# A change to a kernel

A Trainium2 kernel in raw Bass. Each change is traced through the code before it is run; then its result is given, and at the end why.

## The inputs

From the reference program:

~~~python
kernel_name = 'mk_perceiver_d2_seqx_r4_c8f04e'
~~~

The reference program's inputs, by name, type and shape:

~~~text
x: float32 [2, 256, 256]
ctx_1024: float32 [2, 4096, 256]
mask_1x1xSxS2_ik0: int32 [1, 1, 256, 4096]
L0_attn_W_DQ: float32 [256, 32]
L0_attn_b_DQ: float32 [32]
L0_attn_W_UQ: float32 [32, 1024]
L0_attn_b_UQ: float32 [1024]
L0_attn_W_DKV: float32 [256, 32]
L0_attn_b_DKV: float32 [32]
L0_attn_W_UK: float32 [32, 1024]
L0_attn_b_UK: float32 [1024]
L0_attn_W_UV: float32 [32, 1024]
L0_attn_b_UV: float32 [1024]
L0_attn_W_QR: float32 [32, 256]
L0_attn_b_QR: float32 [256]
L0_attn_W_KR: float32 [256, 32]
L0_attn_b_KR: float32 [32]
L0_attn_W_O: float32 [1024, 256]
L0_attn_b_O: float32 [256]
L0_ffn_gate_w: float32 [8, 256]
L0_ffn_we_gate: float32 [8, 256, 688]
L0_ffn_we_up: float32 [8, 256, 688]
L0_ffn_we_down: float32 [8, 688, 256]
L0_ffn_sw_gate: float32 [256, 688]
L0_ffn_sw_up: float32 [256, 688]
L0_ffn_sw_down: float32 [688, 256]
L1_xattn_w_out: float32 [256, 256]
L1_xattn_b_out: float32 [256]
L1_attn_Wq: float32 [256, 256]
L1_attn_bq: float32 [256]
L1_attn_Wk: float32 [256, 256]
L1_attn_bk: float32 [256]
L1_attn_Wv: float32 [256, 256]
L1_attn_bv: float32 [256]
L1_ffn_sim_matrix: float32 [256, 16]
L1_ffn_gates: float32 [16]
L1_ffn_q_proj: float32 [16, 256, 64]
L1_ffn_k_proj: float32 [16, 256, 64]
L1_ffn_v_proj: float32 [16, 256, 64]
L1_ffn_o_proj: float32 [16, 64, 256]
~~~

## The kernel

This version passes the check below. Parts that the changes do not touch are left out, as marked.

~~~python
from contextlib import ExitStack
import numpy as np
import concourse.bass as bass
from concourse import mybir
ALU = mybir.AluOpType
ACT = mybir.ActivationFunctionType
AX = mybir.AxisListType
F32 = mybir.dt.float32
BF16 = mybir.dt.bfloat16
I32 = mybir.dt.int32
P = 128
B, S, D = 2, 256, 256
T = B * S
TT = T // P
DC = D // P
CTX = 4096
QT = S // P
CH = 512
NCH = B * CTX // CH
SLOTS1 = 4
TURNS1 = NCH // SLOTS1
TPB = TURNS1 // B
H2, DK, DCQ, DR = 8, 128, 32, 32
UNITS2 = H2 * B
E3, F3, TOP = 8, 688, 2
FT = (F3 + P - 1) // P
FLAST = F3 - (FT - 1) * P
H4, DH4 = 16, 16
# ... lines 29 to 40 stand in the diff
NF = D // 2 + 1
E6, HD6 = 16, 64
# ... lines 43 to 54 left out
        self.t, self.at = tensor, 0
    def take(self, shape, dt=F32, parts=(0, P), at=None):
        if at is not None:
            self.at = at
        size = 2 if dt == BF16 else 4
        n = int(np.prod(shape)) * size
        n = (n + 3) // 4 * 4
        v = self.t[parts[0]:parts[1], self.at // 4:(self.at + n) // 4]
        self.at += n
        assert self.at <= self.t.shape[1] * 4, (self.at, self.t.shape)
        if dt != F32:
            v = v.bitcast(dt)
        if len(shape) == 1:
            return v
        names = "abcd"[:len(shape)]
        return v.rearrange(f"p ({' '.join(names)}) -> p {' '.join(names)}",
                           **dict(zip(names[1:], shape[1:])))
class Link:
    def __init__(self, eng, sem):
        self.eng, self.sem, self.base, self.k = eng, sem, 0, 0
# ... lines 75 to 78 left out
    def loop(self, i, per):
        self.start, self.per = self.base + self.k, per
        self.base, self.k = self.start + i * per, 0
    def end(self, turns):
        assert self.k == self.per, (self.k, self.per)
        self.base, self.k = self.start + turns * self.per, 0
def build(nc, a, out):
    ctx = ExitStack()
    with ctx:
        def sb(name, shape, dt=F32):
            return ctx.enter_context(nc.sbuf_tensor(name, shape, dt))
        def sem(name):
            return ctx.enter_context(nc.semaphore(name))
        keys_dram = nc.dram_tensor("keys_split", (3, B * D, CTX), BF16, kind="Internal").ap()
        bank = ctx.enter_context(nc.psum_tensor("bank", [P, 8, 512], F32))
        x = sb("x", [P, TT, D])
        xn = sb("xn", [P, TT, D])
        xnT = sb("xnT", [P, DC, T])
        ident = sb("ident", [P, P])
        identb = sb("identb", [P, P], BF16)
# ... lines 99 to 115 left out
        weight = sb("weight", [P, TT, 16])
        small = sb("small", [P, 8])
        square6 = sb("square6", [P, TT + E6])
        root6 = sb("root6", [P, TT + E6])
        half = sb("half", [P, TT + E6])
        woutT = sb("woutT", [P, DC, D])
        A1 = Arena(sb("region1", [P, 16384]))
        A2 = Arena(sb("region2", [P, 12288]))
        A3 = Arena(sb("region3", [P, 16384]))
        ctx_in = [A2.take([4, D], at=0 if s == 0 else None) for s in range(SLOTS1)]
        ctxT = [A2.take([DC, CH]) for s in range(2)]
        geluT = [A2.take([2, S]) for s in range(2)]
        split = [A2.take([3, DC, CH], BF16) for s in range(2)]
        rest = [A2.take([DC, CH]) for s in range(2)]
# ... lines 130 to 135 stand in the diff
        bv2 = A1.take([H2 * DK])
        bo2 = A1.take([D])
        wdown = A1.take([DC, 96])
        downT = A1.take([T])
        qT2 = [A1.take([T]) for s in range(2)]
        kT2 = [A1.take([T]) for s in range(2)]
        wo2 = A3.take([H2, D], at=32768)
        qrT2 = [A3.take([T]) for s in range(2)]
        p2 = [A3.take([QT, S]) for s in range(2)]
        pT2 = [A3.take([2, S]) for s in range(2)]
        sm2 = [A3.take([5, QT]) for s in range(2)]
        w3 = []
        A2.at = 0
        for s in range(2):
            w3.append((A2.take([DC, F3]), A2.take([DC, F3]), A2.take([FT, D])))
        silu = [A2.take([T]) for s in range(2)]
        hid = [A2.take([T]) for s in range(2)]
        ctx_nat = A1.take([KT4, B * D], at=0)
        qT4 = A3.take([U4, S], BF16, at=32768)
        slab = [A3.take([CTX], BF16), A3.take([CTX], BF16), A2.take([CTX], BF16, at=0), A2.take([CTX], BF16)]
        vaug = [A2.take([KT4, 32]) for s in range(2)]
# ... lines 157 to 173 stand in the diff
        dft = A3.take([DC, 2 * NF])
        idft = A3.take([DC, D])
        idft_ny = A3.take([D])
        fold = A3.take([3, DC, 2 * NF])
        brow = A3.take([3, 2 * NF])
        spec = A3.take([3, TT, 2 * NF])
        mag = A3.take([TT, 2 * NF])
        magr = A3.take([3, TT, NF])
        z5 = A3.take([TT, 2 * NF])
        t5 = A3.take([TT, 2 * NF])
        o5T = A3.take([DC, T])
        o5n = A3.take([T])
        w6 = A1.take([DC, E6, QKV], at=0)
# ... lines 187 to 202 left out
        in_x, in_const, in_mask = sem("in_x"), sem("in_const"), sem("in_mask")
        dve_link, pool_link, act_link = sem("dve_link"), sem("pool_link"), sem("act_link")
        setup, identb_ready = sem("setup"), sem("identb_ready")
        ln_var, ln_rstd, xn_ready, xnT_psum, xnT_ready = (
            sem("ln_var"), sem("ln_rstd"), sem("xn_ready"), sem("xnT_psum"), sem("xnT_ready"))
        mask_ready, maskT_psum, maskT_ready = sem("mask_ready"), sem("maskT_psum"), sem("maskT_ready")
# ... lines 209 to 222 left out
        logit3_psum, slab_ones, o4_unit = sem("logit3_psum"), sem("slab_ones"), sem("o4_unit")
# ... lines 224 to 227 left out
        y3_psum, y3_added = sem("y3_psum"), sem("y3_added")
        in_ctx, in_wout = sem("in_ctx"), sem("in_wout")
# ... lines 230 to 235 stand in the diff
        pv_psum, pv_copied, oT_psum, oT_used = (
            sem("pv_psum"), sem("pv_copied"), sem("oT_psum"), sem("oT_used"))
# ... lines 238 to 256 left out
        def bf16_bank(n):
            return bank[:, n, :].bitcast(BF16)
# ... lines 259 to 261 left out
        def _(sp):
# ... lines 263 to 272 left out
            sp.dma_start(mask_raw, a["mask_1x1xSxS2_ik0"].rearrange("a b (t p) k -> p (a b t) k", p=P))\
              .then_inc(in_mask, 16)
# ... lines 275 to 293 left out
            sp.dma_start(wout[:, :, :], a["L1_xattn_w_out"].rearrange("(c p) n -> p c n", p=P)).then_inc(in_wout, 16)
            with sp.Fori(0, TURNS1 - 1) as i:
                for s in range(SLOTS1):
                    sp.wait_ge(out1_pair, 2 * SLOTS1 * i + 2 * s + 2)
                    load_chunk(s, SLOTS1 * i + s + SLOTS1)
            sp.wait_ge(mask_ready, QT)
            sp.dma_start(wo2, a["L0_attn_W_O"].rearrange("(h p) n -> p h n", p=P)).then_inc(in_wo2, 16)
            def load_expert(s, gate, upw, down):
                g, u, d = w3[s]
                sp.dma_start(g, gate.rearrange("(c p) n -> p c n", p=P)).then_inc(in_w3[s], 16)
                sp.dma_start(u, upw.rearrange("(c p) n -> p c n", p=P)).then_inc(in_w3[s], 16)
# ... lines 305 to 307 left out
            def routed(e):
                return [a[n][bass.ds(e, 1)].rearrange("o a b -> (o a) b")
# ... lines 310 to 312 left out
            sp.wait_ge(x_added1, TURNS1 + 1)
            load_expert(0, a["L0_ffn_sw_gate"], a["L0_ffn_sw_up"], a["L0_ffn_sw_down"])
            load_expert(1, *routed(0))
            sp.wait_ge(xn_ready, 3)
# ... lines 317 to 319 left out
            def load_slab(s, u):
                for n, part in enumerate(K_PARTS):
                    sp.dma_start(slab[s][n * DH4:(n + 1) * DH4, :],
                                 keys_dram[part, bass.ds(u * DH4, DH4), :]).then_inc(slab_loaded[s], 16)
# ... lines 324 to 332 left out
            sp.wait_ge(xn_ready, 4)
# ... lines 334 to 336 left out
            with sp.Fori(0, U4 // RING - 1) as i:
                for s in range(RING):
                    sp.wait_ge(score4, GROUPS * RING * i + GROUPS * (s + 1))
                    load_slab(s, RING * i + s + RING)
            sp.wait_ge(v_ready, U4)
            sp.dma_start(sim6, a["L1_ffn_sim_matrix"].rearrange("(c p) e -> p c e", p=P)).then_inc(in_gate6, 16)
            sp.dma_start(gates6, a["L1_ffn_gates"].partition_broadcast(P)).then_inc(in_gate6, 16)
            sp.wait_ge(score4, GROUPS * U4)
            sp.wait_ge(max_taken, MAXES * U4)
# ... lines 346 to 362 left out
        def _(pool):
            link = Link(pool, pool_link)
            nc.gpsimd.memset(minus_half[:, :], -0.5).then_inc(setup, 1)
            nc.gpsimd.memset(half[:, :], 0.5).then_inc(setup, 1)
# ... lines 367 to 370 left out
                nc.gpsimd.tensor_tensor(out=rstd[:, :], in0=var_eps[:, :], in1=minus_half[:, :], op=ALU.pow)\
                  .then_inc(ln_rstd, 1)
# ... lines 373 to 382 stand in the diff
                        pool.wait_ge(low_ready, b * (NCH // B) + 2 * j + s + 1)
                        for part in range(3):
                            pool.dma_start(
                                keys_dram[part, bass.ds(b * D, D), bass.ds((2 * j + s) * CH, CH)]
                                .rearrange("(c p) f -> p c f", p=P),
                                split[s][:, part, :, :]).then_inc(stored[s], 16)
            def slab_rows_of_ones(slots):
                for s in slots:
                    nc.gpsimd.memset(slab[s][KROWS:KALL, :], 1.0).then_inc(slab_ones, 1)
# ... lines 392 to 394 left out
            pool.wait_ge(xn_ready, 3)
# ... lines 396 to 399 left out
            for u in range(2):
                nc.gpsimd.tensor_copy(vaug[u][:, :, 0:DH4], ctx_nat[:, :, u * DH4:(u + 1) * DH4])\
# ... lines 402 to 414 stand in the diff
              .then_inc(pow_ready, 1)
            inverse_root(5)
            pool.wait_ge(pow_arg, 2)
            nc.gpsimd.tensor_tensor(out=root6[:, 0:TT], in0=square6[:, 0:TT], in1=half[:, 0:TT], op=ALU.pow)\
              .then_inc(pow_ready, 1)
        @block.scalar
        def _(act):
            def norm_out(n):
                act.wait_ge(xnT_psum, n + 1)
                nc.scalar.activation(xnT[:, :, :], bank[:, 0:2, :], ACT.Copy).then_inc(xnT_ready, 1)
            norm_out(0)
# ... lines 426 to 430 left out
            def turn1(i, more):
                for s in range(SLOTS1):
                    c = SLOTS1 * i + s
                    for p in range(2):
                        act.wait_ge(h1_ready, 2 * c + p + 1)
                        nc.scalar.activation(geluT[p].rearrange("p a b -> p (a b)"), bank[:, 2 + p, :],
                                             ACT.Gelu_apprx_tanh).then_inc(gelu_ready, 1)
                    if more or s < SLOTS1 - 1:
                        ctxT_out(s + 1, c + 1)
                    act.wait_ge(rest_ready, c + 2)
                    nc.scalar.activation(split[s % 2][:, 1, :, :], rest[s % 2], ACT.Copy).then_inc(mid_ready, 1)
            act.wait_ge(ctxT_psum, 1)
            nc.scalar.activation(ctxT[0], bank[:, 0:2, :], ACT.Copy).then_inc(ctxT_ready, 1)
# ... lines 444 to 446 left out
            for g in range(GROUPS * 2):
                act.wait_ge(maskT_psum, g + 1)
                nc.scalar.activation(maskT[:, 2 * g:2 * g + 2, :].rearrange("p a b -> p (a b)"),
                                     bf16_bank(2 + g % 2)[:, 0:512], ACT.Copy).then_inc(maskT_ready, 1)
            act.wait_ge(wout_psum, 1)
            nc.scalar.activation(woutT[:, :, :], bank[:, 4:6, 0:D], ACT.Copy).then_inc(wout_ready, 1)
# ... lines 453 to 478 left out
            for n in range(UNITS2):
                if n + 1 < UNITS2:
                    if (n + 1) % B == 0:
                        heads_out((n + 1) // B)
# ... lines 483 to 486 left out
            norm_out(2)
# ... lines 488 to 493 left out
                    nc.scalar.activation(silu[f % 2][0:m, :], bank[0:m, f % 2, :], ACT.Silu).then_inc(silu_ready, 1)
            silus(0)
# ... lines 496 to 502 stand in the diff
                u0 = (t // QT) * H4 + half_h * 8
# ... lines 504 to 518 stand in the diff
            nc.scalar.activation(col6[:, 0, :], gates6, ACT.Exp, scale=-1.0).then_inc(gate_exp, 1)
            act.wait_ge(fold_psum, 1)
            for n in range(3):
                nc.scalar.activation(fold[:, n, :, :], bank[:, 2 + 2 * n:4 + 2 * n, 0:2 * NF], ACT.Copy)\
# ... lines 523 to 529 stand in the diff
                    act.wait_ge(spec_psum, k + 2)
                    o = 4 * ((k // 2) % 2)
                    nc.scalar.activation(spec[:, n, t:t + 2, :], bank[:, o:o + 2, 0:2 * NF], ACT.Copy)\
                      .then_inc(spec_ready, 1)
            for n in range(3):
                act.wait_ge(mag_ready, n + 1)
                nc.scalar.activation(magr[:, n, :, :], magr[:, n, :, :], ACT.Sqrt).then_inc(root_ready, 1)
# ... lines 537 to 543 stand in the diff
            nc.scalar.activation(qT6[0:HD6, :], bank[0:HD6, 0, :], ACT.Copy)
            nc.scalar.activation(kT6[0:HD6, :], bank[0:HD6, 1, :], ACT.Copy).then_inc(qk6_ready, 1)
            for t in range(TT):
                w = S if t % QT else P
# ... lines 548 to 550 left out
            for t in range(TT):
                act.wait_ge(mixT_psum, t + 1)
                nc.scalar.activation(mixT[t % 2], bank[:, 2 * (t % 2):2 * (t % 2) + 2, :].rearrange("p a (j q) -> p (a j) q", q=P),
                                     ACT.Copy).then_inc(mixT_ready, 1)
# ... lines 555 to 562 stand in the diff
                last.then_inc(xnT_psum, 1)
                pe.wait_ge(xnT_ready, n + 1)
# ... lines 565 to 567 left out
            norm_T(0)
            def ctx_T(s, c, fills):
                pe.wait_ge(ctx_loaded[s], 16 * fills)
                for t in range(4):
                    for d in range(DC):
                        last = nc.tensor.transpose(bank[:, 6 * (s % 2) + d, t * P:(t + 1) * P],
                                                   ctx_in[s][:, t, d * P:(d + 1) * P], ident[:, :])
                last.then_inc(ctxT_psum, 1)
            def turn1(b, i, more):
                for s in range(SLOTS1):
                    c = SLOTS1 * i + s
                    pe.wait_ge(ctxT_ready, c + 1)
                    for p in range(2):
                        for t in range(2):
                            f = (2 * p + t) * P
                            for d in range(DC):
                                last = mm(bank[:, 2 + p, t * S:(t + 1) * S], ctxT[s % 2][:, d, f:f + P],
                                          xnT[:, d, b * S:(b + 1) * S], start=(d == 0), stop=(d == DC - 1))
                        last.then_inc(h1_ready, 1)
                    if more or s < SLOTS1 - 1:
                        s1 = (s + 1) % SLOTS1
                        ctx_T(s1, c + 1, i + 1 if s1 else i + 2)
                    if s == 0:
                        pe.wait_ge(x_added1, i + 1)
                    for p in range(2):
                        pe.wait_ge(gelu_ready, 2 * c + p + 1)
                        for t in range(2):
                            for q in range(QT):
                                last = mm(bank[:, 4 + q, 0:D], geluT[p][:, t, q * P:(q + 1) * P],
                                          ctx_in[s][:, 2 * p + t, :], start=(s + p + t == 0),
                                          stop=(s == SLOTS1 - 1 and p + t == 2))
                        last.then_inc(out1_pair, 1)
            ctx_T(0, 0, 1)
            with pe.Fori(0, TPB) as i:
                turn1(0, i, True)
            for i in range(TPB, TURNS1):
                turn1(1, i, i < TURNS1 - 1)
            pe.wait_ge(mask_ready, QT)
            pe.wait_ge(x_added1, TURNS1 + 1)
            for g in range(GROUPS * 2):
                if g >= 2:
                    pe.wait_ge(maskT_ready, g - 1)
                for k in range(2):
# ... lines 611 to 617 stand in the diff
                for o in range(DC):
                    last = nc.tensor.transpose(bank[:, 4 + c, o * P:(o + 1) * P], wout[:, o, c * P:(c + 1) * P], ident[:, :])
            last.then_inc(wout_psum, 1)
            pe.wait_ge(maskT_ready, GROUPS * 2)
            pe.wait_ge(wout_ready, 1)
            norm_T(1)
            pe.wait_ge(in_w2, 16 * N_W2)
            for c in range(DC):
                last = mm(bank[0:96, 2, :], wdown[:, c, :], xnT[:, c, :], start=(c == 0), stop=(c == DC - 1))
# ... lines 627 to 703 left out
            def expert(s, n, fills):
                k0 = n * FT
                pe.wait_ge(in_w3[s], fills * 64)
                for f in range(FT):
                    m = P if f < FT - 1 else FLAST
                    for w, o, done in ((0, 0, gate_psum), (1, 2, up_psum)):
                        for c in range(DC):
                            last = mm(bank[0:m, o + f % 2, :], w3[s][w][:, c, f * P:f * P + m], xnT[:, c, :],
# ... lines 712 to 716 left out
            expert(0, 0, 1)
# ... lines 718 to 724 stand in the diff
                    pe.wait_ge(qT_ready, n - 1)
                t, hh = n // 2, n % 2
                for h in range(8):
                    last = nc.tensor.transpose(bf16_bank(2 + n % 2)[0:KROWS, h * P:(h + 1) * P],
                                               q_rows[:, t, hh * 8 + h, :], identb[:, :])
# ... lines 730 to 732 left out
            def max_piece(s, u, m):
# ... lines 734 to 737 left out
                mm(bank[:, 4 + q, :], qT4[0:KROWS, bass.ds(u, 1), q * P:(q + 1) * P].rearrange("p o q -> p (o q)"),
                   slab[s][0:KROWS, c * CH:(c + 1) * CH], start=True, stop=True).then_inc(max_psum, 1)
# ... lines 740 to 768 stand in the diff
                def piece(g, n):
                    m = AHEAD + 2 * g + n
                    if m < MAXES:
                        if left >= 1:
                            max_piece(s1, u + 1, m)
                    elif left >= 2:
                        max_piece(s2, u + 2, m - MAXES)
# ... lines 776 to 805 stand in the diff
            pe.wait_ge(slab_loaded[1], 16 * TERMS)
            for m in range(AHEAD):
                max_piece(1, 1, m)
            negmax_T(0)
            pe.wait_ge(negT_ready, 1)
# ... lines 811 to 821 stand in the diff
                    o = (t // QT) * D + c * P
                    last = nc.tensor.transpose(bank[:, 4 + c, t * P:(t + 1) * P], o4[:, t % QT, o:o + P], ident[:, :])
            last.then_inc(o4T_psum, 1)
            pe.wait_ge(o4T_ready, 1)
            for t in range(TT):
                for c in range(DC):
                    last = mm(bank[:, t // 2, (t % 2) * D:(t % 2 + 1) * D], o4T[:, c, t * P:(t + 1) * P], woutT[:, c, :],
# ... lines 829 to 831 left out
            for n in range(3):
                for o in range(DC):
                    for c in range(DC):
                        last = mm(bank[:, 2 + 2 * n + o, 0:2 * NF], w5[:, n, c, o * P:(o + 1) * P], dft[:, c, :],
# ... lines 836 to 838 left out
            for n in range(3):
                for c in range(DC):
                    last = mm(bank[0:1, 2 + n, 0:2 * NF], b5[:, n, c:c + 1], dft[:, c, :],
# ... lines 842 to 848 stand in the diff
            last.then_inc(norm6_psum, 1)
            for n in range(3):
                for t in range(TT):
# ... lines 852 to 855 left out
                    for c in range(DC):
                        mm(o, xnT[:, c, t * P:(t + 1) * P], fold[:, n, c, :], start=(c == 0), stop=False)
                    mm(o, ones[0:1, :], brow[0:1, n, :], start=False, stop=True).then_inc(spec_psum, 1)
            pe.wait_ge(spec_ready, 6)
            pe.wait_ge(z_ready, 1)
            for t in range(TT):
                o = bank[:, 4 + t, 0:2 * NF]
                if t % QT:
                    mm(o, ones[:, :], z5[:, t - 1, :], start=True, stop=False)
                mm(o, tri[:, :], z5[:, t, :], start=(t % QT == 0), stop=True).then_inc(sum_psum, 1)
            pe.wait_ge(o5_ready, 1)
            for t in range(TT):
                nc.tensor.transpose(bank[:, 0, t * P:(t + 1) * P], t5[:, t, 0:P], ident[:, :])
                nc.tensor.transpose(bank[:, 1, t * P:(t + 1) * P], t5[:, t, NF:NF + P], ident[:, :])
                last = nc.tensor.transpose(bank[0:1, 2, t * P:(t + 1) * P], t5[:, t, NF - 1:NF], ident[:, :])
            last.then_inc(o5T_psum, 1)
            pe.wait_ge(o5T_ready, 2)
            for t in range(TT):
                for c in range(DC):
# ... lines 875 to 881 stand in the diff
                    last = mm(bank[:, 2, t * E6:(t + 1) * E6], xnT[:, c, t * P:(t + 1) * P], sim6[:, c, :],
                              start=(c == 0), stop=(c == DC - 1))
            last.then_inc(logit6_psum, 1)
            for k in range(TT * E6 // 2):
# ... lines 886 to 888 left out
                for c in range(DC):
                    last = mm(bank[:, DEEP6[k % len(DEEP6)], 0:2 * QKV], xnT[:, c, t * P:(t + 1) * P],
# ... lines 891 to 893 left out
            for t in range(TT):
                nc.tensor.transpose(bank[0:HD6, 0, t * P:(t + 1) * P], qkv[:, t, 0:HD6], ident[:, :])
# ... lines 896 to 928 left out
        def _(dve):
            v = nc.vector
            link = Link(dve, dve_link)
            def layer_norm(n):
# ... lines 933 to 938 left out
                v.tensor_scalar(var_eps[:, :], moments[:, :, 1], EPS, None, ALU.add).then_inc(ln_var, 1)
# ... lines 940 to 943 left out
                last.then_inc(xn_ready, 1)
                dve.wait_ge(xn_ready, n + 1)
            def wide(r, n):
                return r.unsqueeze(2).broadcast_to([P, TT, n])
            def top2(vals, n, low):
                eq, rank, first, second = (pick[:, k, :, 0:n] for k in range(4))
                order = rev[:, 0:n].unsqueeze(1).broadcast_to([P, TT, n])
                for k, hot in enumerate((first, second)):
                    src = vals if k == 0 else eq
                    link(v.tensor_reduce(red[:, 0, :], src, AX.X, ALU.max))
                    link(v.tensor_tensor(rank, src, wide(red[:, 0, :], n), ALU.is_equal))
                    link(v.tensor_tensor(rank, rank, order, ALU.mult))
                    link(v.tensor_reduce(red[:, 1, :], rank, AX.X, ALU.max))
                    link(v.tensor_tensor(hot, rank, wide(red[:, 1, :], n), ALU.is_equal))
                    if k == 0:
                        link(v.tensor_scalar(eq, hot, low, None, ALU.mult))
                        link(v.tensor_tensor(eq, eq, vals, ALU.add))
                link(v.tensor_tensor(first, first, second, ALU.add))
                return first
            dve.wait_ge(in_const, 16 * N_CONST)
            v.tensor_copy(identb[:, :], ident[:, :]).then_inc(identb_ready, 1)
            v.memset(small[0:1, 0:1], 0.0).then_inc(x_added1, 1)
            v.memset(small[0:1, 1:2], 0.0).then_inc(pv_copied, 1)
# ... lines 967 to 981 stand in the diff
                dve.wait_ge(out1_pair, 2 * SLOTS1 * (i + 1))
# ... lines 983 to 993 stand in the diff
            link(v.tensor_tensor(x[:, :, :], x[:, :, :], bo2.unsqueeze(1).broadcast_to([P, TT, D]), ALU.add))
            for n in range(TT * 2):
                t, c = n // 2, n % 2
                dve.wait_ge(v2_psum, n + 1)
                v.tensor_tensor(v2[:, t, c * 512:(c + 1) * 512], bank[:, n % 2, :], bv2[:, c * 512:(c + 1) * 512],
                                ALU.add).then_inc(v2_ready, 1)
            def max2(n):
                s = n % 2
                dve.wait_ge(score2, n + 1)
                link(v.tensor_reduce(sm2[s][:, 0, :], bank[:, 6 + s, :].rearrange("p (q k) -> p q k", q=QT), AX.X, ALU.max))
                v.tensor_scalar(sm2[s][:, 1, :], sm2[s][:, 0, :], -SCALE2, None, ALU.mult).then_inc(nmax2, 1)
# ... lines 1005 to 1022 left out
            v.tensor_tensor(prob[:, :, 0:E3], logits, wide(red[:, 0, :], E3), ALU.subtract).then_inc(logit3, 1)
# ... lines 1024 to 1032 left out
            v.tensor_tensor(x[:, :, :], x[:, :, :], bank[:, 4:8, 0:D], ALU.add).then_inc(y3_added, 1)
            dve.wait_ge(exp3, 1)
            pr = prob[:, :, 0:E3]
# ... lines 1036 to 1057 left out
            xq = xn[:, :, :].rearrange("p t (h d) -> p t h d", d=DH4)
            rest_q = q_rest.rearrange("p t (h d) -> p t h d", d=DH4)
            def term(n):
                return q_rows[:, :, :, n * DH4:(n + 1) * DH4]
            link(v.tensor_copy(term(0), xq))
            link(v.tensor_tensor(rest_q, xq, term(0), ALU.subtract))
            link(v.tensor_copy(term(1), rest_q))
            link(v.tensor_tensor(term(2), rest_q, term(1), ALU.subtract))
            v.tensor_copy(term(3), term(0))
            v.tensor_copy(term(4), term(1))
            v.tensor_copy(term(5), term(0)).then_inc(q_rows_ready, 1)
            for s in range(2):
# ... lines 1070 to 1081 stand in the diff
            def negmax_parts(s, u):
# ... lines 1083 to 1132 stand in the diff
            dve.wait_ge(o4_ready, 1)
            dve.wait_ge(y4_psum, TT)
            link(v.tensor_tensor(x[:, :, :], x[:, :, :], bank[:, 0:2, :].rearrange("p a (b d) -> p (a b) d", d=D), ALU.add))
            layer_norm(4)
            dve.wait_ge(in_gate6, 32)
            v.tensor_tensor(sim2, sim6, sim6, ALU.mult).then_inc(sim_sq, 1)
            dve.wait_ge(gate_exp, 1)
            link(v.tensor_scalar(col6[:, 2, :], col6[:, 0, :], 1.0, None, ALU.add))
            link(v.reciprocal(col6[:, 3, :], col6[:, 2, :]))
# ... lines 1142 to 1146 left out
            for n in range(3):
# ... lines 1148 to 1150 left out
                v.tensor_tensor(magr[:, n, :, :], mag[:, :, 0:NF], mag[:, :, NF:2 * NF], ALU.add).then_inc(mag_ready, 1)
            re, im = slice(0, NF), slice(NF, 2 * NF)
            def product(o, l, r, tmp, sign):
                add, sub = (ALU.add, ALU.subtract) if sign > 0 else (ALU.subtract, ALU.add)
# ... lines 1155 to 1181 left out
            v.tensor_reduce(square6[:, 0:TT], sq6, AX.X, ALU.add).then_inc(pow_arg, 1)
# ... lines 1183 to 1201 left out
            v.tensor_tensor(prob[:, :, :], gated, wide(red[:, 2, :], E6), ALU.subtract).then_inc(exp6w_arg, 1)
# ... lines 1203 to 1221 left out
            v.tensor_copy(small[:, 0:1], red[:, 0, 0:1]).then_inc(qkv_ready, 1)
            for t in range(TT):
# ... lines 1224 to 1229 left out
                v.tensor_reduce(row6[:, 2, t:t + 1], p6[:, t, 0:lo + P], AX.X, ALU.max, negate=True).then_inc(nmax6, 1)
            for t in range(TT):
# ... lines 1232 to 1234 left out
                v.tensor_scalar(p6[:, t, 0:w], p6[:, t, 0:w], row6[:, 0, t:t + 1], None, ALU.mult).then_inc(norm6, 1)
# ... lines 1236 to 1279 left out
~~~

## The check

Each version is built for the chip and then run in the instruction-level simulator with its race detector on. The run must end, and the outputs must be finite and agree with the reference within bounds. A version can fail by a data race, a semaphore race, a deadlock, NaN or inf, wrong values, a read of memory that it has not written, or a refusal by the build. The simulator fills memory that was never written with NaN and refuses most reads of bytes that still belong to an earlier tile.

## Change 1, to the kernel above

~~~diff
--- before.py
+++ after.py
@@ -29,12 +29,15 @@
 U4 = B * H4
 TERMS = 6
 KROWS = TERMS * DH4
-KALL = KROWS + 3
+KALL = KROWS + 2
 GROUPS = 8
 KT4 = CTX // P
 RING = 4
 MAXES = 2 * GROUPS
 AHEAD = 4
+LAG = 1
+CAPPED = (0, 2, 4, 6)
+PROBS = 4
 MASKED = -float((np.float32(1e20).view(np.uint32) & np.uint32(0xFFFF0000)).view(np.float32))
 K_PARTS = (0, 0, 0, 1, 1, 2)
 Q_PARTS = (0, 1, 2, 0, 1, 0)
@@ -130,6 +133,10 @@
         maskN = A3.take([QT, CTX], BF16, at=0)
         maskT = A3.take([KT4, S], BF16)
         mask_raw = A3.take([QT, CTX], I32)
+        capN = A3.take([QT, CTX], BF16, at=32768)
+        unmasked = sb("unmasked", [P, QT, 2])
+        cap_low = sb("cap_low", [P, QT])
+        summer = sb("summer", [P, DH4 + 1])
         v2 = A1.take([TT, H2 * DK], at=0)
         oT2 = A1.take([H2, T])
         up = A1.take([2, H2 * DK])
@@ -157,17 +164,16 @@
         at = A2.at
         q_rows = A2.take([TT, H4, KROWS], BF16)
         q_rest = A2.take([TT, D])
-        prob4 = [A2.take([4, S], at=at if s == 0 else None) for s in range(2)]
+        prob4 = [A2.take([4, S], at=at if s == 0 else None) for s in range(PROBS)]
         junk = [A2.take([CH], BF16) for q in range(QT)]
         pv_sb = A2.take([S])
-        o4 = A2.take([QT, B * D])
-        o4T = A2.take([DC, T])
+        o4 = xn[:, :, :].rearrange("p t d -> p (t d)").rearrange("p (q e) -> p q e", q=QT)
+        o4T = xnT
         bo4 = A2.take([D])
         cmax = [A2.take([QT, GROUPS]) for s in range(2)]
         negmax = A2.take([2, QT])
         negparts = A2.take([QT, 4], BF16)
-        osum = A2.take([QT, 17])
-        orec = A2.take([QT])
+        orec = A2.take([RING, QT])
         wout = sb("wout", [P, DC, D])
         w5 = A3.take([3, DC, D], at=0)
         b5 = A3.take([3, DC])
@@ -230,6 +236,7 @@
         q_rows_ready, qT_psum, qT_ready = sem("q_rows_ready"), sem("qT_psum"), sem("qT_ready")
         slab_loaded = [sem(f"slab_loaded{s}") for s in range(RING)]
         v_ready = sem("v_ready")
+        summer_ready, capped = sem("summer_ready"), sem("capped")
         score4, exp4_ready = sem("score4"), sem("exp4_ready")
         max_psum, max_taken, negmax_ready, negT_psum, negT_ready = (
             sem("max_psum"), sem("max_taken"), sem("negmax_ready"), sem("negT_psum"), sem("negT_ready"))
@@ -373,10 +380,6 @@
             def carry_wait():
                 nc.gpsimd.tensor_tensor(out=small[0:1, 3:4], in0=half[0:1, 0:1], in1=half[0:1, 0:1], op=ALU.add)
             inverse_root(0)
-            pool.wait_ge(in_mask, 16)
-            for t in range(QT):
-                nc.gpsimd.tensor_scalar(maskN[:, t, :], mask_raw[:, t, :], 0.0, MASKED, ALU.is_equal, ALU.mult)\
-                  .then_inc(mask_ready, 1)
             with pool.Fori(0, B) as b:
                 with pool.Fori(0, NCH // B // 2) as j:
                     for s in range(2):
@@ -402,13 +405,28 @@
                   .then_inc(v_ready, 1)
             pool.wait_ge(v_ready, 2)
             slab_rows_of_ones(range(2, RING))
-            with pool.Fori(0, U4 // 2 - 1) as i:
-                for s in range(2):
-                    pool.wait_ge(v_ready, 2 * i + s + 2)
-                    pool.wait_ge(pv_psum, 2 * i + s + 1)
+            def next_values(s, u):
+                pool.wait_ge(v_ready, u + 1)
+                pool.wait_ge(pv_psum, u)
+                carry_wait()
+                nc.gpsimd.tensor_copy(vaug[(s + 1) % 2][:, :, 0:DH4], ctx_nat[:, :, bass.ds((u + 1) * DH4, DH4)])\
+                  .then_inc(v_ready, 1)
+            def cap_unit(s, u, more):
+                for j, g in enumerate(CAPPED):
+                    pool.wait_ge(exp4_ready, GROUPS * u + g + 1)
                     carry_wait()
-                    nc.gpsimd.tensor_copy(vaug[s][:, :, 0:DH4], ctx_nat[:, :, bass.ds((2 * i + s + 2) * DH4, DH4)])\
-                      .then_inc(v_ready, 1)
+                    pr = prob4[g % PROBS].rearrange("p a b -> p (a b)")
+                    nc.gpsimd.tensor_tensor(out=pr, in0=pr, in1=maskT[:, 4 * g:4 * g + 4, :].rearrange("p a b -> p (a b)"),
+                                            op=ALU.min).then_inc(capped, 1)
+                    if more and j == len(CAPPED) // 2:
+                        next_values(s, u)
+            for s in range(RING):
+                cap_unit(s, s, s > 0)
+            with pool.Fori(1, U4 // RING - 1) as i:
+                for s in range(RING):
+                    cap_unit(s, RING * i + s, True)
+            for s in range(RING):
+                cap_unit(s, U4 - RING + s, s < RING - 1)
             inverse_root(4)
             pool.wait_ge(pow_arg, 1)
             nc.gpsimd.tensor_tensor(out=root6[:, TT:], in0=square6[:, TT:], in1=half[:, TT:], op=ALU.pow)\
@@ -496,7 +514,6 @@
             with act.Fori(0, E3 // 2) as i:
                 for s in range(2):
                     silus(2 * FT * i + FT * (s + 1))
-            norm_out(3)
             for n in range(TT * 2):
                 t, half_h = n // 2, n % 2
                 act.wait_ge(qT_psum, n + 1)
@@ -504,15 +521,23 @@
                 nc.scalar.activation(qT4[0:KROWS, u0:u0 + 8, (t % QT) * P:(t % QT + 1) * P],
                                      bf16_bank(2 + n % 2)[0:KROWS, :].rearrange("p (h q) -> p h q", h=8),
                                      ACT.Copy).then_inc(qT_ready, 1)
-            def softmax_numerators(n0):
+            def sums_out(u):
+                act.wait_ge(pv_psum, u + 1)
+                nc.scalar.activation(pv_sb, bank[:, 6, 0:S], ACT.Copy).then_inc(pv_copied, 1)
+            def softmax_numerators(u, first=False):
                 for g in range(GROUPS):
-                    act.wait_ge(score4, n0 + g + 1)
-                    nc.scalar.activation(prob4[g % 2].rearrange("p a b -> p (a b)"),
+                    if g == LAG and not first:
+                        sums_out(u - 1)
+                    act.wait_ge(score4, GROUPS * u + g + 1)
+                    nc.scalar.activation(prob4[g % PROBS].rearrange("p a b -> p (a b)"),
                                          bank[:, 2 * (g % 2):2 * (g % 2) + 2, :].rearrange("p a b -> p (a b)"),
                                          ACT.Exp, scale=SCALE4).then_inc(exp4_ready, 1)
-            with act.Fori(0, U4 // RING) as i:
+            for s in range(RING):
+                softmax_numerators(s, s == 0)
+            with act.Fori(1, U4 // RING) as i:
                 for s in range(RING):
-                    softmax_numerators(GROUPS * (RING * i + s))
+                    softmax_numerators(RING * i + s)
+            sums_out(U4 - 1)
             act.wait_ge(o4T_psum, 1)
             nc.scalar.activation(o4T, bank[:, 4:6, :], ACT.Copy).then_inc(o4T_ready, 1)
             act.wait_ge(in_gate6, 32)
@@ -523,7 +548,7 @@
                   .then_inc(fold_ready, 1)
             act.wait_ge(fold_psum, 2)
             nc.scalar.activation(brow[0:1, :, :], bank[0:1, 2:5, 0:2 * NF], ACT.Copy).then_inc(fold_ready, 1)
-            norm_out(4)
+            norm_out(3)
             for n in range(3):
                 for t in range(0, TT, 2):
                     k = n * TT + t
@@ -537,7 +562,7 @@
             act.wait_ge(o5T_psum, 1)
             nc.scalar.activation(o5T, bank[:, 0:2, :], ACT.Copy).then_inc(o5T_ready, 1)
             nc.scalar.activation(o5n[0:1, :], bank[0:1, 2, :], ACT.Copy).then_inc(o5T_ready, 1)
-            norm_out(5)
+            norm_out(4)
             act.wait_ge(exp6w_arg, 1)
             nc.scalar.activation(prob[:, :, :], prob[:, :, :], ACT.Exp).then_inc(exp6w, 1)
             act.wait_ge(qk6_psum, 1)
@@ -555,8 +580,8 @@
         @block.tensor
         def _(pe):
             mm = nc.tensor.matmul
-            def norm_T(n):
-                pe.wait_ge(xn_ready, n + 1)
+            def norm_T(n, norms=None):
+                pe.wait_ge(xn_ready, norms or n + 1)
                 for t in range(TT):
                     for c in range(DC):
                         last = nc.tensor.transpose(bank[:, c, t * P:(t + 1) * P], xn[:, t, c * P:(c + 1) * P], ident[:, :])
@@ -611,7 +636,7 @@
                     for q in range(QT):
                         f = (2 * g + k) * P
                         last = nc.tensor.transpose(bf16_bank(2 + g % 2)[:, k * S + q * P:k * S + (q + 1) * P],
-                                                   maskN[:, q, f:f + P], identb[:, :])
+                                                   (capN if g // 2 in CAPPED else maskN)[:, q, f:f + P], identb[:, :])
                 last.then_inc(maskT_psum, 1)
             pe.wait_ge(in_wout, 16)
             for c in range(DC):
@@ -718,7 +743,6 @@
             with pe.Fori(0, E3 // 2) as i:
                 expert(1, 2 * i + 1, i + 1)
                 expert(0, 2 * i + 2, i + 2)
-            norm_T(3)
             pe.wait_ge(q_rows_ready, 1)
             for n in range(TT * 2):
                 if n >= 2:
@@ -740,29 +764,46 @@
             def negmax_T(u):
                 pe.wait_ge(negmax_ready, u + 1)
                 for q in range(QT):
-                    last = nc.tensor.transpose(bf16_bank(7)[KROWS:KALL, q * P:(q + 1) * P], negparts[:, q, 0:3],
+                    last = nc.tensor.transpose(bf16_bank(7)[KROWS:KALL, q * P:(q + 1) * P], negparts[:, q, 0:2],
                                                identb[:, :])
                 last.then_inc(negT_psum, 1)
             def score_products(s, u, g):
                 for k in range(4):
-                    mm(bank[:, 2 * (g % 2) + k // 2, (k % 2) * S:(k % 2 + 1) * S],
-                       slab[s][0:KALL, (4 * g + k) * P:(4 * g + k + 1) * P],
-                       qT4[0:KALL, bass.ds(u, 1), :].rearrange("p o q -> p (o q)"),
-                       start=(k % 2 == 0), stop=False, skip_group_check=True)
+                    last = mm(bank[:, 2 * (g % 2) + k // 2, (k % 2) * S:(k % 2 + 1) * S],
+                              slab[s][0:KALL, (4 * g + k) * P:(4 * g + k + 1) * P],
+                              qT4[0:KALL, bass.ds(u, 1), :].rearrange("p o q -> p (o q)"),
+                              start=(k % 2 == 0), stop=(g in CAPPED and k % 2 == 1), skip_group_check=True)
+                if g in CAPPED:
+                    last.then_inc(score4, 1)
             def score_mask(g):
+                if g in CAPPED:
+                    return
                 for k in range(2):
                     last = mm(bank[:, 2 * (g % 2) + k, :], identb[:, :],
                               maskT[:, 4 * g + 2 * k:4 * g + 2 * k + 2, :].rearrange("p a b -> p (a b)"),
                               start=False, stop=True, skip_group_check=True)
                 last.then_inc(score4, 1)
-            def values_group(s, n0, g):
-                pe.wait_ge(exp4_ready, n0 + g + 1)
+            def values_group(s, u, g):
+                if g == 0:
+                    pe.wait_ge(v_ready, u + 1)
+                    pe.wait_ge(pv_copied, u + 1)
+                if g in CAPPED:
+                    pe.wait_ge(capped, len(CAPPED) * u + CAPPED.index(g) + 1)
+                else:
+                    pe.wait_ge(exp4_ready, GROUPS * u + g + 1)
                 for k in range(4):
-                    last = mm(bank[32 * k:32 * k + 32, 6, 0:S], vaug[s][:, 4 * g + k, :], prob4[g % 2][:, k, :],
+                    last = mm(bank[32 * k:32 * k + 32, 6, 0:S], vaug[s % 2][:, 4 * g + k, :], prob4[g % PROBS][:, k, :],
                               start=(g == 0), stop=(g == GROUPS - 1), skip_group_check=True)
                 if g == GROUPS - 1:
                     last.then_inc(pv_psum, 1)
-            def unit(s, u, fills, left=3):
+            def sum_rows(s, u):
+                pe.wait_ge(pv_copied, u + 2)
+                for q in range(QT):
+                    o = 256 + (QT * (s % RING) + q) * (DH4 + 1)
+                    last = mm(bank[:, 7, o:o + DH4 + 1], pv_sb[:, q * P:(q + 1) * P], summer[:, :], start=True, stop=True)
+                if s % RING == RING - 1:
+                    last.then_inc(oT_psum, 1)
+            def unit(s, u, fills, first=False, left=3):
                 s1, s2 = (s + 1) % RING, (s + 2) % RING
                 def slab_there(r):
                     pe.wait_ge(slab_loaded[r], (fills + (1 if r < s else 0)) * 16 * TERMS)
@@ -776,30 +817,28 @@
                 for g in range(GROUPS):
                     if left >= 2 and 2 * g + AHEAD == MAXES:
                         slab_there(s2)
+                    piece(g, 0)
+                    if not first or g > 0:
+                        pe.wait_ge(exp4_ready, GROUPS * u + g)
                     if g < GROUPS - 1:
-                        piece(g, 0)
                         score_products(s, u, g + 1)
                         piece(g, 1)
                         score_mask(g + 1)
-                    if g == 0:
-                        pe.wait_ge(v_ready, u + 1)
-                        pe.wait_ge(pv_copied, u + 1)
-                    if g == GROUPS - 1:
-                        piece(g, 0)
-                    values_group(s % 2, GROUPS * u, g)
+                    else:
+                        if left >= 1:
+                            pe.wait_ge(negT_ready, u + 2)
+                            score_products(s1, u + 1, 0)
+                        piece(g, 1)
+                        if left >= 1:
+                            score_mask(0)
+                    if g >= LAG:
+                        values_group(s, u, g - LAG)
+                    elif not first:
+                        values_group(s + 1, u - 1, GROUPS + g - LAG)
+                    if g == LAG + 1 and not first:
+                        sum_rows(s - 1, u - 1)
                     if left >= 1 and g == GROUPS - 2:
                         negmax_T(u + 1)
-                if left >= 1:
-                    pe.wait_ge(negT_ready, u + 2)
-                    score_products(s1, u + 1, 0)
-                piece(GROUPS - 1, 1)
-                if left >= 1:
-                    score_mask(0)
-                pe.wait_ge(pv_copied, u + 2)
-                for q in range(QT):
-                    last = nc.tensor.transpose(bank[:, 7, 256 + q * P:256 + (q + 1) * P], pv_sb[:, q * P:(q + 1) * P],
-                                               ident[:, :])
-                last.then_inc(oT_psum, 1)
             pe.wait_ge(slab_loaded[0], 16 * TERMS)
             for m in range(MAXES):
                 max_piece(0, 0, m)
@@ -811,11 +850,17 @@
             score_products(0, 0, 0)
             score_mask(0)
             pe.wait_ge(slab_ones, RING)
-            with pe.Fori(0, U4 // RING - 1) as i:
+            pe.wait_ge(summer_ready, 1)
+            for s in range(RING):
+                unit(s, s, 1, s == 0)
+            with pe.Fori(1, U4 // RING - 1) as i:
                 for s in range(RING):
                     unit(s, RING * i + s, i + 1)
             for s in range(RING):
-                unit(s, U4 - RING + s, U4 // RING, RING - 1 - s)
+                unit(s, U4 - RING + s, U4 // RING, False, RING - 1 - s)
+            for g in range(GROUPS - LAG, GROUPS):
+                values_group(RING - 1, U4 - 1, g)
+            sum_rows(RING - 1, U4 - 1)
             pe.wait_ge(o4_ready, 1)
             for t in range(TT):
                 for c in range(DC):
@@ -842,7 +887,7 @@
                               start=(c == 0), stop=(c == DC - 1))
             last.then_inc(fold_psum, 1)
             pe.wait_ge(fold_ready, 4)
-            norm_T(4)
+            norm_T(3, 5)
             pe.wait_ge(sim_sq, 1)
             for c in range(DC):
                 last = mm(bank[:, 3, 0:E6], ones[:, :], sim2[:, c, :], start=(c == 0), stop=(c == DC - 1))
@@ -875,7 +920,7 @@
                     mm(bank[:, 4 + t, 0:D], o5T[:, c, t * P:(t + 1) * P], idft[:, c, :], start=(c == 0), stop=False)
                 mm(bank[:, 4 + t, 0:D], o5n[0:1, t * P:(t + 1) * P], idft_ny[0:1, :], start=False, stop=True)\
                     .then_inc(y5_psum, 1)
-            norm_T(5)
+            norm_T(4, 6)
             pe.wait_ge(in_w6, 16 * N_W6)
             for t in range(TT):
                 for c in range(DC):
@@ -967,15 +1012,36 @@
             v.memset(small[0:1, 2:3], 0.0).then_inc(rest_ready, 1)
             dve.wait_ge(in_x, 16)
             layer_norm(0)
-            def turn1(b, i, first=False):
+            def mask_step(c):
+                if c == 3:
+                    dve.wait_ge(in_mask, 16)
+                if 3 <= c < 11:
+                    q, k = (c - 3) // 4, (c - 3) % 4 * 1024
+                    last = v.tensor_scalar(maskN[:, q, k:k + 1024], mask_raw[:, q, k:k + 1024], 0.0, MASKED,
+                                           ALU.is_equal, ALU.mult)
+                    if c == 10:
+                        link(last)
+                elif 11 <= c < 15:
+                    q, k = (c - 11) // 2, (c - 11) % 2
+                    last = v.tensor_reduce(unmasked[:, q, k:k + 1], maskN[:, q, k * 2048:(k + 1) * 2048], AX.X, ALU.max)
+                    if c == 14:
+                        link(last)
+                        link(v.tensor_reduce(cap_low[:, :], unmasked[:, :, :], AX.X, ALU.max))
+                        link(v.tensor_scalar(cap_low[:, :], cap_low[:, :], 1.0 / MASKED, None, ALU.mult))
+                elif c == 15:
+                    for q in range(QT):
+                        v.tensor_scalar(capN[:, q, :], maskN[:, q, :], -MASKED, cap_low[:, q:q + 1], ALU.add, ALU.max)\
+                         .then_inc(mask_ready, 1)
+            def turn1(b, i):
                 for s in range(SLOTS1):
                     c, r = SLOTS1 * i + s, s % 2
                     dve.wait_ge(ctxT_ready, c + 1)
-                    if not first or s >= 2:
+                    if c >= 2:
                         dve.wait_ge(stored[r], 48 * (SLOTS1 // 2 * i + s // 2))
                     v.tensor_copy(split[r][:, 0, :, :], ctxT[r]).then_inc(high_ready, 1)
                     dve.wait_ge(high_ready, c + 1)
                     v.tensor_tensor(rest[r], ctxT[r], split[r][:, 0, :, :], ALU.subtract).then_inc(rest_ready, 1)
+                    mask_step(c)
                     dve.wait_ge(mid_ready, c + 1)
                     v.tensor_tensor(split[r][:, 2, :, :], rest[r], split[r][:, 1, :, :], ALU.subtract)\
                      .then_inc(low_ready, 1)
@@ -983,11 +1049,8 @@
                 dve.wait_ge(x_added1, i + 1)
                 xs = x[:, b * QT:(b + 1) * QT, :]
                 v.tensor_tensor(xs, xs, bank[:, 4:6, 0:D], ALU.add).then_inc(x_added1, 1)
-            turn1(0, 0, True)
-            with dve.Fori(1, TPB) as i:
-                turn1(0, i)
-            with dve.Fori(TPB, TURNS1) as i:
-                turn1(1, i)
+            for i in range(TURNS1):
+                turn1(i // TPB, i)
             dve.wait_ge(x_added1, TURNS1 + 1)
             layer_norm(1)
             dve.wait_ge(in_w2, 16 * N_W2)
@@ -1070,12 +1133,14 @@
                 v.memset(vaug[s][:, :, DH4 + 1:32], 0.0)
                 last = v.memset(vaug[s][:, :, DH4:DH4 + 1], 1.0)
             last.then_inc(v_blank, 1)
+            v.tensor_reduce(summer[:, :], ident[:, :].rearrange("p (k d) -> p d k", k=4)[:, 0:DH4 + 1, :], AX.X, ALU.add)\
+             .then_inc(summer_ready, 1)
             dve.wait_ge(qT_ready, TT * 2)
             def take_max(s, u, m):
                 k = u * MAXES + m
                 q, c = m % 2, m // 2
                 dve.wait_ge(max_psum, k + 1)
-                v.memset(small[0:1, 1 + q:2 + q], 0.0)
+                v.memset(small[0:1, 4 + q:5 + q], 0.0)
                 v.tensor_tensor_reduce(out=junk[q], in0=bank[:, 4 + q, :], in1=maskN[:, q, c * CH:(c + 1) * CH], scale=1.0,
                                        scalar=-3.0e38, op0=ALU.add, op1=ALU.max, accum_out=cmax[s][:, q, c:c + 1])\
                  .then_inc(max_taken, 1)
@@ -1083,50 +1148,52 @@
                 dve.wait_ge(max_taken, u * MAXES + MAXES)
                 link(v.tensor_reduce(negmax[:, 0, :], cmax[s], AX.X, ALU.max, negate=True))
                 link(v.tensor_copy(negparts[:, :, 0], negmax[:, 0, :]))
-                link(v.tensor_tensor(negmax[:, 1, :], negmax[:, 0, :], negparts[:, :, 0], ALU.subtract))
-                link(v.tensor_copy(negparts[:, :, 1], negmax[:, 1, :]))
-                v.tensor_tensor(negparts[:, :, 2], negmax[:, 1, :], negparts[:, :, 1], ALU.subtract)\
+                v.tensor_tensor(negparts[:, :, 1], negmax[:, 0, :], negparts[:, :, 0], ALU.subtract)\
                  .then_inc(negmax_ready, 1)
             def negmax_row(u):
                 dve.wait_ge(negT_psum, u + 1)
                 v.tensor_copy(qT4[KROWS:KALL, bass.ds(u, 1), :].rearrange("p o q -> p (o q)"),
                               bf16_bank(7)[KROWS:KALL, 0:S]).then_inc(negT_ready, 1)
-            def unit(s, u, left=2):
+            def rows_out(i):
+                dve.wait_ge(oT_psum, i + 1)
+                sums = bank[:, 7, 256:256 + RING * QT * (DH4 + 1)].rearrange("p (u q d) -> p u q d", u=RING, q=QT)
+                link(v.reciprocal(orec, sums[:, :, :, DH4]))
+                v.tensor_tensor(o4[:, :, bass.ds(i * RING * DH4, RING * DH4)].rearrange("p q (u d) -> p q u d", u=RING),
+                                sums[:, :, :, 0:DH4].rearrange("p u q d -> p q u d"),
+                                orec.rearrange("p u q -> p q u").unsqueeze(3).broadcast_to([P, QT, RING, DH4]),
+                                ALU.mult).then_inc(o4_unit, 1)
+            def unit(s, u, before=None, left=2):
                 if left >= 1:
                     for m in range(AHEAD, MAXES):
-                        take_max(1 - s, u + 1, m)
-                    negmax_parts(1 - s, u + 1)
+                        take_max(1 - s % 2, u + 1, m)
+                        if m == AHEAD + 2 * (LAG + 1) + 1 and before is not None:
+                            rows_out(before)
+                    negmax_parts(1 - s % 2, u + 1)
                 if left >= 2:
                     for m in range(AHEAD // 2):
-                        take_max(s, u + 2, m)
+                        take_max(s % 2, u + 2, m)
                 if left >= 1:
                     negmax_row(u + 1)
                 if left >= 2:
-                    take_max(s, u + 2, AHEAD // 2)
-                dve.wait_ge(pv_psum, u + 1)
-                v.tensor_copy(pv_sb, bank[:, 6, 0:S]).then_inc(pv_copied, 1)
-                if left >= 2:
-                    take_max(s, u + 2, AHEAD // 2 + 1)
-                dve.wait_ge(oT_psum, u + 1)
-                parts = bank[:, 7, 256:512].rearrange("p (q j d) -> p q d j", q=QT, j=4)[:, :, 0:DH4 + 1, :]
-                link(v.tensor_reduce(osum, parts, AX.X, ALU.add))
-                link(v.reciprocal(orec, osum[:, :, DH4]))
-                v.tensor_tensor(o4[:, :, bass.ds(u * DH4, DH4)], osum[:, :, 0:DH4],
-                                orec.unsqueeze(2).broadcast_to([P, QT, DH4]), ALU.mult).then_inc(o4_unit, 1)
+                    for m in range(AHEAD // 2, AHEAD):
+                        take_max(s % 2, u + 2, m)
             for m in range(MAXES):
                 take_max(0, 0, m)
             negmax_parts(0, 0)
             for m in range(AHEAD):
                 take_max(1, 1, m)
             negmax_row(0)
-            with dve.Fori(0, U4 // 2 - 1) as i:
-                link.loop(i, 12)
-                for s in range(2):
-                    unit(s, 2 * i + s)
-            link.end(U4 // 2 - 1)
-            unit(0, U4 - 2, 1)
-            unit(1, U4 - 1, 0)
-            dve.wait_ge(o4_unit, U4)
+            for s in range(RING):
+                unit(s, s)
+            with dve.Fori(1, U4 // RING - 1) as i:
+                link.loop(i - 1, 2 * RING + 1)
+                for s in range(RING):
+                    unit(s, RING * i + s, i - 1 if s == 0 else None)
+            link.end(U4 // RING - 2)
+            for s in range(RING):
+                unit(s, U4 - RING + s, U4 // RING - 2 if s == 0 else None, RING - 1 - s)
+            rows_out(U4 // RING - 1)
+            dve.wait_ge(o4_unit, U4 // RING)
             dve.wait_ge(in_wout, 32)
             v.tensor_tensor(x[:, :, :], x[:, :, :], bo4.unsqueeze(1).broadcast_to([P, TT, D]), ALU.add)\
              .then_inc(o4_ready, 1)
~~~

### Trace

1. The diff in order.
- Constants: KALL 99→98, plus LAG=1, CAPPED=(0,2,4,6), PROBS=4.
- Buffers: `capN` in A3 at byte 32768; `unmasked`, `cap_low`, `summer` as new SBUF tensors.
- A2: four `prob4`, `o4` laid over `xn`, `o4T = xnT`, `osum` dropped, `orec` [RING, QT].
- Semaphores `summer_ready`, `capped`.
- Pool: mask building removed; `next_values` and `cap_unit` (an elementwise min on `prob4`) added.
- ACT: norm 3 dropped and renumbered, `sums_out` moved here from DVE, `prob4[g % PROBS]`.
- PE: `norm_T(n, norms)`, capped mask transposes, a value product lagging by one group, `sum_rows` into bank 7.
- DVE: `mask_step`, unrolled `turn1`, `summer`, two max parts, `rows_out` once per four units.

2. A2 bytes. `vaug` follows two slabs of 8192 bytes, so `at` = 16384 + 2·4096 = 24576. Four `prob4` of 4096 end at 40960. `junk` ends at 43008, `pv_sb` at 44032, `bo4` at 45056, and the small buffers near 45248. The arena has 49152, so it fits. `prob4` covers `q_rows` (12288 bytes) and `q_rest` (4096). Does ACT overwrite `q_rows` early? PE reads all rows before any score product, and ACT waits on `score4`. The read of `q_rest` for `term(2)` is linked before `q_rows_ready`. Closed.

3. A3 bytes. `maskN` is 2·4096·2 = 16384 bytes at 0..16384. `maskT` is 32·256·2 = 16384, to 32768. `mask_raw` is 2·4096·4 = 32768, to 65536. `capN` is 32768..49152, so it covers `mask_raw[:, 0, :]`. Is the raw mask still being read when `capN` is written? `mask_step` reads it for c = 3..10, and c = 10 ends with `link(last)` on the DVE. `capN` is written at c = 15. That overlay holds.

4. Which other views start there? `wo2 = A3.take([H2, D], at=32768)` is 8·256·4 = 8192 bytes, 32768..40960. `capN[:, 0, :]` is 4096·2 = 8192 bytes: the same range exactly.

5. Who writes `wo2`, and after what? SP runs its loop for i = 0..2 (TURNS1 = 4), the last wait being `out1_pair` ≥ 8·2 + 2·3 + 2 = 24. Then comes `sp.wait_ge(mask_ready, QT)` and at once `sp.dma_start(wo2, ...)`. Formerly `mask_ready` = 2 meant that `mask_raw` had been read for the last time, and PE transposed only from `maskN` at 0..16384. Now `mask_ready` reaches 2 when the two `capN` writes finish, before anything has read them.

6. Who reads `capN`? PE waits for `mask_ready` ≥ 2 and `x_added1` ≥ 5, then for g = 0..15 transposes `(capN if g // 2 in CAPPED else maskN)[:, q, f:f + P]`. For g = 0, q = 0 this is `capN[:, 0, 0:128]` and then 128:256. The last capped pair is g = 12, 13. `x_added1` = 5 needs the last turn's `out1_pair` = 32 and a DVE add, which stands after `mask_step(15)`. SP waits for neither `x_added1` nor `maskT_psum` before the DMA.

7. Could some other edge order them? The DMA starts once `mask_ready` = 2. The first transpose starts on a separate chain from the same increment. No printed line makes SP wait for PE's transposes, nor PE wait on `in_wo2` before them; a wait on `in_wo2` there would only leave `wo2` in place of the caps. The SP lines between the turn loop and the DMA are printed in full. The Trainium skill's page "DMA: Bandwidth & Descriptors" gives the completion semaphore as the ordering a DMA has, and nothing here uses one between these two. So a DMA write of SBUF and PE reads of the same bytes are unordered. If the DMA lands first, the caps of query tile 0 are weight bytes.

8. Mask arithmetic. A masked key has `maskN` = MASKED, so the cap is 0; an unmasked key gives about 1e20. `cap_low` is 0 with any key open, otherwise MASKED/MASKED = 1. `min(exp, cap)` then masks the product, so the idea is sound apart from the overlay. Two parts of the maximum leave a small residue common to all keys of a query, which the normalization cancels.

9. `prob4` reuse. ACT group g+4 overwrites slot g%4 after `score4`. PE issues that product after `values_group(g)`: at loop step g+3 it scores g+4, having done values for g+1 at step g+2. The product's completion carries the order, since the skill's TensorE page says matmuls complete in program order. Pool's cap on that slot precedes, because `values_group` waited on `capped`.

10. Bank 7. `sum_rows` writes columns 256..391; `negmax_T` uses the first 128 fp32 columns of the same bank. Do `rows_out` on DVE and PE meet there? In unit 4, `rows_out` runs after m = 9, whose piece is issued at g = 2. `sum_rows(3)` at g = 2 needs `pv_copied` ≥ 5, which ACT gives at its g = 1 in unit 4. `negmax_T` at g = 6 waits on `negmax_ready`, which DVE raises after `rows_out`. Neither a cycle nor a collision appears.

11. Link count per DVE trip: two per `negmax_parts` over four units, plus one in `rows_out`, is 9 = 2·RING + 1. It agrees.

12. Norm numbering. `norm_T(3, 5)` waits for `xn_ready` 5 and `xnT_ready` 4, and `norm_out(3)` waits for `xnT_psum` 4: consistent. Lines 940 to 942 of `layer_norm` are left out. `o4` on `xn` is overwritten by `layer_norm(4)` only after `y4_psum`, after all its transposes. `activation(o4T, ...)` receives the tensor itself rather than a slice; no printed line settles whether the builder takes that.

13. Weighing: the `wo2` DMA against the `capN` transposes is unordered on every schedule, and it occurs at the start of the attention phase, before any of the later changed code. The race detector should report it. Wrong values would be only its consequence. A refusal over the bare `o4T` is possible but unsupported. The forecast is a data race in A3 at bytes 32768..40960.

Verdict before the run: it fails with a data race (chance of passing: 4 in 100).

### Result

The version was refused by the build.

~~~text
AssertionError: tensor_tensor on nc.gpsimd: min with in0 dt.float32, in1 dt.bfloat16 and out dt.float32 has no Pool-engine datapath: with a floating-point out the Pool engine runs only pow, or add, subtract and mult on floating-point inputs (neuron-cc: NCC_IBIR766 "the Pool engine only supports pow/add/subtract/mult for float TensorTensor", or NCC_IXCG966 / NCC_IXCG083 when in0 is a 32- or 64-bit integer); use nc.vector.tensor_tensor
  line 1344, in kernel: build(nc, views, out)
  line 369, in build: @block.gpsimd
  line 424, in _: cap_unit(s, s, s > 0)
  line 419, in cap_unit: nc.gpsimd.tensor_tensor(out=pr, in0=pr, in1=maskT[:, 4 * g:4 * g + 4, :].rearrange("p a b -> p (a b)"),
~~~

## Trying a fix

The build refuses `min` in `nc.gpsimd.tensor_tensor` at the first `cap_unit(s, s, s > 0)`: with a float output a Pool `tensor_tensor` allows only pow, add, subtract and mult, and the change put an `ALU.min` there. A 0/1 multiply would not replace it: a fully masked query has maximum MASKED, its unmasked scores give exp of about 1e20, and only a minimum with 1 tames inf. VectorE must therefore take the minimum, keeping `capped`. Group g goes after piece AHEAD + 2g + 1, group 6 after `negmax_row`, before PE needs each. Pool keeps `next_values`. Behind the refusal stands trace step 7's unordered `wo2` DMA; SP must wait for all 16 `maskT_psum` counts. The bare `o4T = xnT` of step 12 is sliced as the other operands are.

~~~diff
--- before.py
+++ after.py
@@ -169,5 +169,5 @@
         pv_sb = A2.take([S])
         o4 = xn[:, :, :].rearrange("p t d -> p (t d)").rearrange("p (q e) -> p q e", q=QT)
-        o4T = xnT
+        o4T = xnT[:, :, :]
         bo4 = A2.take([D])
         cmax = [A2.take([QT, GROUPS]) for s in range(2)]
@@ -304,5 +304,5 @@
                     sp.wait_ge(out1_pair, 2 * SLOTS1 * i + 2 * s + 2)
                     load_chunk(s, SLOTS1 * i + s + SLOTS1)
-            sp.wait_ge(mask_ready, QT)
+            sp.wait_ge(maskT_psum, GROUPS * 2)
             sp.dma_start(wo2, a["L0_attn_W_O"].rearrange("(h p) n -> p h n", p=P)).then_inc(in_wo2, 16)
             def load_expert(s, gate, upw, down):
@@ -412,20 +412,11 @@
                 nc.gpsimd.tensor_copy(vaug[(s + 1) % 2][:, :, 0:DH4], ctx_nat[:, :, bass.ds((u + 1) * DH4, DH4)])\
                   .then_inc(v_ready, 1)
-            def cap_unit(s, u, more):
-                for j, g in enumerate(CAPPED):
-                    pool.wait_ge(exp4_ready, GROUPS * u + g + 1)
-                    carry_wait()
-                    pr = prob4[g % PROBS].rearrange("p a b -> p (a b)")
-                    nc.gpsimd.tensor_tensor(out=pr, in0=pr, in1=maskT[:, 4 * g:4 * g + 4, :].rearrange("p a b -> p (a b)"),
-                                            op=ALU.min).then_inc(capped, 1)
-                    if more and j == len(CAPPED) // 2:
-                        next_values(s, u)
-            for s in range(RING):
-                cap_unit(s, s, s > 0)
+            for s in range(1, RING):
+                next_values(s, s)
             with pool.Fori(1, U4 // RING - 1) as i:
                 for s in range(RING):
-                    cap_unit(s, RING * i + s, True)
-            for s in range(RING):
-                cap_unit(s, U4 - RING + s, s < RING - 1)
+                    next_values(s, RING * i + s)
+            for s in range(RING - 1):
+                next_values(s, U4 - RING + s)
             inverse_root(4)
             pool.wait_ge(pow_arg, 1)
@@ -1163,8 +1154,18 @@
                                 orec.rearrange("p u q -> p q u").unsqueeze(3).broadcast_to([P, QT, RING, DH4]),
                                 ALU.mult).then_inc(o4_unit, 1)
+            def cap(u, g):
+                dve.wait_ge(exp4_ready, GROUPS * u + g + 1)
+                pr = prob4[g % PROBS].rearrange("p a b -> p (a b)")
+                v.tensor_tensor(pr, pr, maskT[:, 4 * g:4 * g + 4, :].rearrange("p a b -> p (a b)"),
+                                ALU.min).then_inc(capped, 1)
             def unit(s, u, before=None, left=2):
+                if left < 1:
+                    for g in CAPPED[:-1]:
+                        cap(u, g)
                 if left >= 1:
                     for m in range(AHEAD, MAXES):
                         take_max(1 - s % 2, u + 1, m)
+                        if (m - AHEAD) % 2 == 1 and (m - AHEAD) // 2 in CAPPED:
+                            cap(u, (m - AHEAD) // 2)
                         if m == AHEAD + 2 * (LAG + 1) + 1 and before is not None:
                             rows_out(before)
@@ -1175,4 +1176,5 @@
                 if left >= 1:
                     negmax_row(u + 1)
+                cap(u, CAPPED[-1])
                 if left >= 2:
                     for m in range(AHEAD // 2, AHEAD):
~~~

VectorE has the minimum, and each cap waits only for a group that PE scored one step earlier, so no cycle appears. Each unit still gives four `capped` counts, the caps add no link, and Pool still fills units 2 to U4 - 1. PE's mask transposes need nothing that SP loads later. The risks are the left-out waits in `max_piece` and `layer_norm`, and faults further down the build that the refusal hid. Chance of passing: 66 in 100.

The patched version passed the check.

The run confirms that the build accepts the VectorE minimum and that its order holds in the simulator; the patched version was not run on a chip. The patch cures the fault, but moves all of the capping from Pool to VectorE. The `wo2` wait and the `o4T` slice were not tested alone. "only a minimum with 1 tames inf" and "VectorE must therefore take the minimum" say too much: a clamp at another finite bound before the 0/1 multiply would also tame inf.

## Why change 1 failed

The rule that decides the case comes from the message: with a floating-point output, a Pool `tensor_tensor` runs only pow, or add, subtract and mult on floating-point inputs. Before the change, the Pool `tensor_tensor` calls printed used `ALU.pow` and `ALU.add`, and Pool built the mask with `tensor_scalar`, so the rule was kept. The refusal falls while the kernel is being built, and no semaphore or data order comes into it.

On a chip. The build refuses this version, so no program exists and nothing reaches a chip.

The trace in hindsight. Step 1 noted "an elementwise min on `prob4`", and step 8 checked its arithmetic and called the idea "sound apart from the overlay"; neither asked whether Pool has a float min between two tensors. The engine, the op and both dtypes are printed, and min was the new op among Pool's printed `tensor_tensor` calls, which made it the one to question.

Step 13 then ranked a run-time race first, although a refused build comes before any run. The race of steps 5 to 7 between the `wo2` DMA and the `capN` transposes follows from the printed lines, but no run showed it. In the patched version SP waits for `maskT_psum` ≥ 2·GROUPS = 16, which covers every mask transpose.

To carry over. When a change moves work to Pool with an op that the kernel has not used there, check that instruction form, op and the operand dtypes together before tracing any order. A float `tensor_tensor` min is refused on Pool, while the same minimum on VectorE was accepted here.
